# ScalarE schedule between attention and experts: activation-table warm-ups and the order of the early expert weight rounding

A Trainium2 kernel in raw Bass, reviewed for correctness before it was run.

## The reference

~~~python
import numpy as np
import jax
import jax.numpy as jnp
def _softmax(x, axis=-1):
    return jax.nn.softmax(x, axis=axis)
def _gelu(x):
    return jax.nn.gelu(x, approximate=True)
def _silu(x):
    return jax.nn.silu(x)
def _sigmoid(x):
    return jax.nn.sigmoid(x)
def _layernorm(x, axis=-1, eps=1e-05):
    m = jnp.mean(x, axis=axis, keepdims=True)
    v = jnp.var(x, axis=axis, keepdims=True)
    return (x - m) / jnp.sqrt(v + eps)
def _scatter_add(tgt, idx, src, axis=0):
    return tgt.at[idx].add(src)
def _segment_sum(src, seg, n):
    return jax.ops.segment_sum(src, seg, n)
kernel_name = 'mk_xattn_ffn_d1_seqx_r8_134eed'
def setup_inputs(seed: int=0):
    np.random.seed(seed)
    _w = jnp.asarray
    def _rec_inputs():
        import jax
        import jax.numpy as jnp
        _rk = jax.random.key(seed)
        x = -0.0003929 + 0.9999 * jax.random.normal(jax.random.fold_in(_rk, 1), (2, 256, 256), jnp.float32)
        _lenS = 256 - jax.random.randint(jax.random.fold_in(_rk, 7), (2,), 0, max(1, 256 // 4) + 1, jnp.int32)
        _lenS2 = 512 - jax.random.randint(jax.random.fold_in(_rk, 8), (2,), 0, max(1, 512 // 4) + 1, jnp.int32)
        _ctx_2048P = jax.random.normal(jax.random.fold_in(_rk, 11), (2, 16, 256), jnp.float32)
        _ctx_2048c = jax.random.dirichlet(jax.random.fold_in(_rk, 511), 0.3 * jnp.ones((16,), jnp.float32), (2, 512))
        _ctx_2048t = jnp.einsum('bsk,bkd->bsd', _ctx_2048c, _ctx_2048P)
        _ctx_2048t = _ctx_2048t * jax.lax.rsqrt(jnp.mean(jnp.square(_ctx_2048t)) + 1e-12) * 0.953939
        ctx_2048 = -0.000514642 + 1.00011 * (_ctx_2048t + 0.3 * jax.random.normal(jax.random.fold_in(_rk, 611), (2, 512, 256), jnp.float32))
        _validS = jnp.arange(256)[None, :] < _lenS[:, None]
        _validS2 = jnp.arange(512)[None, :] < _lenS2[:, None]
        _causal = jnp.tril(jnp.ones((256, 256), dtype=bool))
        mask_BxSxS2_ff0 = jnp.where(jnp.ones((2, 256, 512), dtype=bool), 0.0, -1000000000.0).astype(jnp.float32)
        return (x, ctx_2048, mask_BxSxS2_ff0)
    x, ctx_2048, mask_BxSxS2_ff0 = _rec_inputs()
    def _L0_xattn_setup():
        import jax, jax.numpy as jnp
        import numpy as np
        NUM_HEADS = 16
        EPS = 1e-08
        def _dyn_quant(x):
            s = jnp.maximum(jnp.max(jnp.abs(x), axis=-1, keepdims=True) / 127.0, EPS)
            q = jnp.clip(jnp.round(x / s), -127.0, 127.0)
            return (q, s)
        def _quant_weight(w):
            s = jnp.maximum(jnp.max(jnp.abs(w), axis=1, keepdims=True) / 127.0, EPS)
            q = jnp.clip(jnp.round(w / s), -127.0, 127.0)
            return (q, s)
        def _w8a8_linear(x, w, b):
            qx, sx = _dyn_quant(x)
            qw, sw = _quant_weight(w)
            y = jnp.einsum('bnc,oc->bno', qx, qw) * (sx * sw[:, 0])
            return y + b
        key = jax.random.key(seed)
        ks = jax.random.split(key, 9)
        B, N, L, C = (2, 512, 64, 256)
        sc = 0.02
        return {'x': jax.random.normal(ks[0], (B, N, C), jnp.float32), 'cond': jax.random.normal(ks[1], (B, L, C), jnp.float32), 'mask': jnp.zeros((B, N, L), jnp.float32), 'wq': jax.random.normal(ks[2], (C, C), jnp.float32) * sc, 'bq': jnp.zeros((C,), jnp.float32), 'wk': jax.random.normal(ks[3], (C, C), jnp.float32) * sc, 'bk': jnp.zeros((C,), jnp.float32), 'wv': jax.random.normal(ks[4], (C, C), jnp.float32) * sc, 'bv': jnp.zeros((C,), jnp.float32), 'wo': jax.random.normal(ks[5], (C, C), jnp.float32) * sc, 'bo': jnp.zeros((C,), jnp.float32)}
    _L0_xattn_all = _L0_xattn_setup()
    _L0_xattn_in = {k: v for k, v in _L0_xattn_all.items() if k in ('wq', 'bq', 'wk', 'bk', 'wv', 'bv', 'wo', 'bo')}
    del _L0_xattn_all
    def _L0_ffn_setup():
        import jax, jax.numpy as jnp
        import numpy as np
        NUM_EXPERTS = 32
        TOP_K = 8
        THRESHOLD = 0.8
        HIDDEN = 256
        INTER = 96
        key = jax.random.key(seed)
        k1, k2, k3, k4 = jax.random.split(key, 4)
        hidden_states = jax.random.normal(k1, (2, 128, HIDDEN), jnp.float32)
        gate_weight = jax.random.normal(k2, (NUM_EXPERTS, HIDDEN), jnp.float32) * 0.02
        gate_up_proj = jax.random.normal(k3, (NUM_EXPERTS, 2 * INTER, HIDDEN), jnp.float32) * 0.02
        down_proj = jax.random.normal(k4, (NUM_EXPERTS, HIDDEN, INTER), jnp.float32) * 0.02
        return {'hidden_states': hidden_states, 'gate_weight': gate_weight, 'gate_up_proj': gate_up_proj, 'down_proj': down_proj}
    _L0_ffn_all = _L0_ffn_setup()
    _L0_ffn_in = {k: v for k, v in _L0_ffn_all.items() if k in ('gate_weight', 'gate_up_proj', 'down_proj')}
    del _L0_ffn_all
    return {'x': x, 'ctx_2048': ctx_2048, 'mask_BxSxS2_ff0': mask_BxSxS2_ff0, 'L0_xattn_wq': _L0_xattn_in['wq'], 'L0_xattn_bq': _L0_xattn_in['bq'], 'L0_xattn_wk': _L0_xattn_in['wk'], 'L0_xattn_bk': _L0_xattn_in['bk'], 'L0_xattn_wv': _L0_xattn_in['wv'], 'L0_xattn_bv': _L0_xattn_in['bv'], 'L0_xattn_wo': _L0_xattn_in['wo'], 'L0_xattn_bo': _L0_xattn_in['bo'], 'L0_ffn_gate_weight': _L0_ffn_in['gate_weight'], 'L0_ffn_gate_up_proj': _L0_ffn_in['gate_up_proj'], 'L0_ffn_down_proj': _L0_ffn_in['down_proj']}
def reference(x, ctx_2048, mask_BxSxS2_ff0, L0_xattn_wq, L0_xattn_bq, L0_xattn_wk, L0_xattn_bk, L0_xattn_wv, L0_xattn_bv, L0_xattn_wo, L0_xattn_bo, L0_ffn_gate_weight, L0_ffn_gate_up_proj, L0_ffn_down_proj):
    import jax
    import jax.numpy as jnp
    def _L0_xattn_ref(x, cond, mask, wq, bq, wk, bk, wv, bv, wo, bo):
        import jax, jax.numpy as jnp
        import numpy as np
        NUM_HEADS = 16
        EPS = 1e-08
        def _dyn_quant(x):
            s = jnp.maximum(jnp.max(jnp.abs(x), axis=-1, keepdims=True) / 127.0, EPS)
            q = jnp.clip(jnp.round(x / s), -127.0, 127.0)
            return (q, s)
        def _quant_weight(w):
            s = jnp.maximum(jnp.max(jnp.abs(w), axis=1, keepdims=True) / 127.0, EPS)
            q = jnp.clip(jnp.round(w / s), -127.0, 127.0)
            return (q, s)
        def _w8a8_linear(x, w, b):
            qx, sx = _dyn_quant(x)
            qw, sw = _quant_weight(w)
            y = jnp.einsum('bnc,oc->bno', qx, qw) * (sx * sw[:, 0])
            return y + b
        B, N, C = x.shape
        L = cond.shape[1]
        H = NUM_HEADS
        D = C // H
        inv_sqrt_d = np.float32(1.0 / np.sqrt(D))
        q = _w8a8_linear(x, wq, bq).reshape(B, N, H, D).transpose(0, 2, 1, 3)
        k = (cond @ wk.T + bk).reshape(B, L, H, D).transpose(0, 2, 1, 3)
        v = (cond @ wv.T + bv).reshape(B, L, H, D).transpose(0, 2, 1, 3)
        scores = jnp.einsum('bhnd,bhld->bhnl', q, k) * inv_sqrt_d + mask[:, None]
        attn = jax.nn.softmax(scores, axis=-1)
        o = jnp.einsum('bhnl,bhld->bhnd', attn, v)
        o = o.transpose(0, 2, 1, 3).reshape(B, N, C)
        return _w8a8_linear(o, wo, bo)
    def _L0_ffn_ref(hidden_states, gate_weight, gate_up_proj, down_proj):
        import jax, jax.numpy as jnp
        import numpy as np
        NUM_EXPERTS = 32
        TOP_K = 8
        THRESHOLD = 0.8
        HIDDEN = 256
        INTER = 96
        B, S, H = hidden_states.shape
        x = hidden_states.reshape(-1, H)
        logits = x @ gate_weight.T
        probs = jax.nn.softmax(logits.astype(jnp.float32), axis=-1).astype(logits.dtype)
        top_vals, top_idx = jax.lax.top_k(probs, TOP_K)
        renorm = top_vals / jnp.clip(jnp.sum(top_vals, axis=-1, keepdims=True), 1e-12)
        cum = jnp.cumsum(renorm, axis=-1)
        num_keep = jnp.minimum(jnp.sum((cum < THRESHOLD).astype(jnp.int32), axis=-1) + 1, TOP_K)
        active = jnp.arange(TOP_K)[None, :] < num_keep[:, None]
        rw = top_vals * active.astype(top_vals.dtype)
        rw = rw / jnp.clip(jnp.sum(rw, axis=-1, keepdims=True), 1e-12)
        combine = jnp.sum(jax.nn.one_hot(top_idx, NUM_EXPERTS, dtype=rw.dtype) * rw[..., None], axis=1)
        def body(acc, params):
            w_gu, w_d, ce = params
            gu = x @ w_gu.T
            g, u = jnp.split(gu, 2, axis=-1)
            h = jax.nn.silu(g) * u
            return (acc + h @ w_d.T * ce[:, None], None)
        out, _ = jax.lax.scan(body, jnp.zeros_like(x), (gate_up_proj, down_proj, combine.T))
        return out.reshape(B, S, H)
    x = x + _L0_xattn_ref(_layernorm(x, axis=-1), ctx_2048, mask_BxSxS2_ff0, L0_xattn_wq, L0_xattn_bq, L0_xattn_wk, L0_xattn_bk, L0_xattn_wv, L0_xattn_bv, L0_xattn_wo, L0_xattn_bo)
    x = x + _L0_ffn_ref(_layernorm(x, axis=-1), L0_ffn_gate_weight, L0_ffn_gate_up_proj, L0_ffn_down_proj)
    return x
_drawn_inputs = setup_inputs
def setup_inputs(seed=0):
    import zlib
    import numpy as np
    out = dict(_drawn_inputs(seed))
    spreads = {'L0_xattn_bq': (0.0, 0.8),
     'L0_xattn_bk': (0.0, 0.8),
     'L0_xattn_bv': (0.0, 0.1),
     'L0_xattn_bo': (0.0, 0.1)}
    factors = {'L0_xattn_wq': 8.0,
     'L0_xattn_wk': 8.0,
     'L0_ffn_gate_weight': 8.0,
     'L0_ffn_gate_up_proj': 8.0,
     'L0_ffn_down_proj': 8.0}
    for name, (base, spread) in spreads.items():
        noise = np.random.default_rng([zlib.crc32(name.encode()), seed]).standard_normal(out[name].shape)
        drawn = base * np.exp(spread * noise) if base else spread * noise
        out[name] = jnp.asarray(drawn.astype(out[name].dtype))
    for name, factor in factors.items():
        out[name] = (out[name] * factor).astype(out[name].dtype)
    return out
~~~

## The kernel before

This version passed the check below.

Parts that the change does not touch are left out, as marked.

~~~python
from contextlib import ExitStack
import concourse.bass as bass
from concourse import mybir
F32 = mybir.dt.float32
F32R = mybir.dt.float32r
BF16 = mybir.dt.bfloat16
ALU = mybir.AluOpType
ACT = mybir.ActivationFunctionType
AX = mybir.AxisListType
P = 128
B, N, L, C = 2, 256, 512, 256
H = 16
D = C // H
TOK = B * N
NT = TOK // P
NTB = N // P
CK = C // P
LC = L // P
HG = 4
G = H // HG
GC = HG * D
E, INTER, TOPK = 32, 96, 8
FT = E * INTER // P
WGU = CK * 2 * P
WRAW = WGU + C
V_BANKS = (7, 4)
V_EARLY = 4
PT_BANKS = (2, 3, 4, 6)
XT_BANKS = (4, 5, 2, 3)
KEEP = 0.8
LN_EPS = 1e-5
Q_EPS = 1e-8
QMAX = 127.0
ROUND = 12582912.0
BIG = 3.0e38
def build(nc, x, ctx_t, mask, wq, bq_t, wk_t, bk_t, wv_t, bv, wo, bo, gate_t, gu_t, down_t, out):
    with ExitStack() as stack:
        def sem(name):
            return stack.enter_context(nc.semaphore(name))
        def sb_in(scope, name, shape, dt=F32):
            return scope.enter_context(nc.sbuf_tensor(name, shape, dt))
        def sb(name, shape, dt=F32):
            return sb_in(stack, name, shape, dt)
        ident = sb("ident", [P, P])
        ident_bf = sb("ident_bf", [P, P], BF16)
        ones_row = sb("ones_row", [1, P])
        act_warm = sb("act_warm", [1, 1])
        hi_lo_sum = sb("hi_lo_sum", [P, GC])
        head_band = sb("head_band", [P, 2, H])
        head_mask = sb("head_mask", [P, H])
        part_col = sb("part_col", [P, 1])
        part_step = sb("part_step", [P, 1])
        expert_of = sb("expert_of", [P, FT * P], BF16)
        part_mod = sb("part_mod", [P, 1])
        expert_sel = sb("expert_sel", [P, FT * P], BF16)
        x_sb = sb("x_sb", [P, NT, C])
        x_bo = x_sb
        x2 = x_sb
        xn = sb("xn", [P, NT, C])
        wo_sb = sb("wo_sb", [P, CK, C])
        woq = sb("woq", [P, CK, C], BF16)
        woq_t = sb("woq_t", [P, CK, C], BF16)
        wq_scale_col = sb("wq_scale_col", [P, G])
        wo_scale_row = sb("wo_scale_row", [1, C])
        wo_scale = sb("wo_scale", [P, C])
        gate_sb = sb("gate_sb", [P, CK, E])
        bq_sb = sb("bq_sb", [P, G])
        bk_sb = sb("bk_sb", [P, CK])
        bo_sb = sb("bo_sb", [P, C])
        ln_stats = sb("ln_stats", [P, 2, NT, 6])
        ln_mv = sb("ln_mv", [P, 2, NT, 2])
        ln_var = sb("ln_var", [P, 2, NT])
        ln_std = sb("ln_std", [P, 2, NT])
        ln_rstd = sb("ln_rstd", [P, 2, NT])
        amax = sb("amax", [P, 4, NT])
        scale = sb("scale", [P, 4, NT])
        rscale = sb("rscale", [P, 4, NT])
        o_max = sb("o_max", [P, 2, NT])
        neg_max = sb("neg_max", [P, NT])
        p_sum = sb("p_sum", [P, NT, H])
        o_sb = sb("o_sb", [P, NT, C])
        ot_sb = sb("ot_sb", [P, TOK])
        r_max = sb("r_max", [P, NT])
        r_sum = sb("r_sum", [P, 3, NT])
        r_p = sb("r_p", [P, NT, E + TOPK])
        r_act = sb("r_act", [P, NT, TOPK])
        r_zero = sb("r_zero", [P, TOPK])
        first = ExitStack()
        def sb(name, shape, dt=F32):
            return sb_in(first, name, shape, dt)
        ctx_sb = sb("ctx_sb", [P, CK, B * L])
        ctx_hi = sb("ctx_hi", [P, CK, B * L], F32R)
        ctx_lo = sb("ctx_lo", [P, CK, B * L], F32R)
        wv_sb = sb("wv_sb", [P, CK, C])
        wv_hi = sb("wv_hi", [P, CK, C], F32R)
        wv_lo = sb("wv_lo", [P, CK, C], F32R)
        bv_sb = sb("bv_sb", [P, C])
        wk_sb = sb("wk_sb", [P, CK, C])
        wk_hi = sb("wk_hi", [P, CK, C], F32R)
        wk_lo = sb("wk_lo", [P, CK, C], F32R)
        wq_sb = sb("wq_sb", [P, CK, C])
        wqq = sb("wqq", [P, CK, C], BF16)
        wqq_t = sb("wqq_t", [P, CK * G, 2, GC], BF16)
        xq = sb("xq", [P, NT, C], BF16)
        xq_t = sb("xq_t", [P, CK, TOK], BF16)
        x_scale_row = sb("x_scale_row", [1, TOK])
        wq_scale_row = sb("wq_scale_row", [1, G, 2, GC])
        first.close()
        w_raw_gu = sb_in(stack, "w_raw_gu", [P, FT, WGU])
        second = ExitStack()
        def sb(name, shape, dt=F32):
            return sb_in(second, name, shape, dt)
        prob = sb("prob", [P, NT, L])
        pt_hi = sb("pt_hi", [P, B, LC, N], F32R)
        pt_lo = sb("pt_lo", [P, B, LC, N], F32R)
        mask_sb = sb("mask_sb", [P, NT, L])
        key = sb("key", [P, G * B * L], F32R)
        val = sb("val", [P, B * LC, H, D])
        val_head = sb("val_head", [P, HG, B * LC, HG * 2 * D], F32R)
        q_hi = sb("q_hi", [P, G * TOK], F32R)
        q_lo = sb("q_lo", [P, G * TOK], F32R)
        qm_hi = sb("qm_hi", [P, TOK], F32R)
        qm_lo = sb("qm_lo", [P, TOK], F32R)
        neg_s = sb("neg_s", [P, NT, L])
        second.close()
        q_f, x_scale_all = neg_s, ot_sb
        def sb(name, shape, dt=F32):
            return sb_in(stack, name, shape, dt)
        w_raw_dn = sb("w_raw_dn", [P, FT, C])
        oq = sb("oq", [P, NT, C], BF16)
        oq_t = sb("oq_t", [P, NT, CK, P], BF16)
        proj = sb("proj", [P, NT, C])
        xn_t = sb("xn_t", [P, CK, TOK])
        xn_hi = sb("xn_hi", [P, CK, TOK], F32R)
        xn_lo = sb("xn_lo", [P, CK, TOK], F32R)
        r_e = sb("r_e", [P, NT, E])
        r_top = sb("r_top", [P, NT, TOPK])
        r_ren = sb("r_ren", [P, NT, TOPK])
        r_cum = sb("r_cum", [P, NT, TOPK])
        r_rw = sb("r_rw", [P, NT, TOPK])
        r_find = sb("r_find", [P, NT, TOPK])
        r_rep = sb("r_rep", [P, NT, E + TOPK])
        comb = sb("comb", [P, NT, E])
        comb3 = sb("comb3", [P, NT, 3, E], BF16)
        comb_part = sb("comb_part", [P, TOK], BF16)
        w_hi_gu = sb("w_hi_gu", [P, 2, WGU], F32R)
        w_lo_gu = sb("w_lo_gu", [P, 2, WGU], F32R)
        w_hi_dn = sb("w_hi_dn", [P, 2, C], F32R)
        w_lo_dn = sb("w_lo_dn", [P, 2, C], F32R)
        silu = sb("silu", [P, 2, TOK])
        gated = sb("gated", [P, 2, TOK])
        hid = sb("hid", [P, 2, TOK])
        hid_hi = sb("hid_hi", [P, 2, TOK], F32R)
        hid_lo = sb("hid_lo", [P, 2, TOK], F32R)
        y_sb = sb("y_sb", [P, NT, C])
        ps = stack.enter_context(nc.psum_tensor("ps", [P, 8, 512], F32))
        def bank(i, n=512, rows=P):
            return ps[0:rows, i, 0:n]
        def bank_bf(i, n):
            return ps[:, i, 0:n // 2].bitcast(BF16)
        loads = ["x", "ctx0", "ctx1", "mask", "wq", "wo", "wk", "wv", "bq", "bk", "bv", "bo", "gate"]
        ld = {n: sem("ld_" + n) for n in loads}
        NGU = 4
        ld_gu = [sem(f"ld_gu{i}") for i in range(NGU)]
        ld_dn = sem("ld_dn")
        names = """ce_mm comb comb_part comb_tp const_ident const_mask const_pad const_sel const_zero
            ctx_hi ctx_lo dn_hi dn_mm dn_split dve_step expd g_mm gated gu_hi gu_split hid hid_hi
            hid_lo k_hi k_lo k_mm lg_exp lg_mm lg_sub o_mm o_read oq oq_t oq_tp ot out_got out_tp p_inv
            pool_step pool_turn pt_hi pt_lo pt_mm pv q_f q_hi q_lo q_mm q_scales q_scales_mm qm rows score
            sel silu sm sm_turn std stored u_mm v_hi v_done v_mm v_sb v_split var w_tp wk_hi wk_lo wo_row
            wo_row_tp wo_sc wo_sc_mm wo_tp woq woq_t wqq wqq_t wv_hi wv_lo x2 x_bo x_row x_row_tp x_scale_mm xn1 xn2 xn_hi xn_lo
            xn_t xn_tp xq xq_t xq_tp y_done y_mm""".split()
        s = {n: sem("s_" + n) for n in names}
        block = stack.enter_context(nc.Block())
        def twice(ap):
            ap = ap.rearrange("p (g c) -> p g c", c=GC)
            return ap.unsqueeze(2).to_broadcast([ap.shape[0], ap.shape[1], 2, GC])
        def group_at(h, width, start, n):
            return bass.ds((h & (H - HG)) * (width // HG) + start, n)
        def at_head(h):
            return bass.ds(h, 1)
        def key_half(i):
            bk, half = i // 2, i % 2
            b, pair = bk // CK, bk % CK
            rows = slice(half * GC, (half + 1) * GC)
            other = slice((1 - half) * GC, (2 - half) * GC)
            at = ((pair * 2 + half) * B + b) * L
            return ps[rows, bk, :], rows, other, slice(at, at + L), bk_sb[rows, pair:pair + 1]
        def pt_bank(t):
            return bank(PT_BANKS[t]).rearrange("p (k n) -> p k n", k=LC)
        def xt_bank(t):
            return bank(XT_BANKS[t], CK * P).rearrange("p (k n) -> p k n", k=CK)
# ... lines 193 to 208 left out
            for half in range(2):
                sp.dma_start(bq_sb[half * GC:(half + 1) * GC, :], bq_t).then_inc(ld["bq"], 16)
            sp.dma_start(bv_sb[:], bv.partition_broadcast(P)).then_inc(ld["bv"], 16)
            sp.dma_start(mask_sb[:], mask.rearrange("b (t p) l -> p (b t) l", p=P)).then_inc(ld["mask"], 16)
            sp.dma_start(wo_sb[:], wo.rearrange("(k p) n -> p k n", p=P)).then_inc(ld["wo"], 16)
            sp.dma_start(bo_sb[:], bo.partition_broadcast(P)).then_inc(ld["bo"], 16)
            sp.dma_start(gate_sb[:], gate_t.rearrange("(k p) n -> p k n", p=P)).then_inc(ld["gate"], 16)
            sp.wait_ge(s["v_done"], B * LC)
            sp.wait_ge(s["k_lo"], G * B)
            sp.wait_ge(s["q_lo"], G)
            for i in range(NGU):
                cut = slice(i * FT // NGU, (i + 1) * FT // NGU)
                sp.dma_start(w_raw_gu[:, cut, :], gu_t[:, cut, :]).then_inc(ld_gu[i], 16)
            sp.wait_ge(s["pv"], H * B)
            sp.dma_start(w_raw_dn[:], down_t).then_inc(ld_dn, 16)
            for t in range(NT):
                sp.wait_ge(s["y_done"], t + 1)
                sp.dma_start(out_dram[:, t, :], y_sb[:, t, :]).then_inc(s["stored"], 16)
            sp.wait_ge(s["stored"], 16 * NT)
        @block.gpsimd
        def _(pool):
            g = nc.gpsimd
            n = [0]
            def step(ins):
                n[0] += 1
                ins.then_inc(s["pool_step"], 1)
                pool.wait_ge(s["pool_step"], n[0])
            step(g.memset(ident[:], 0.0))
            g.affine_select(out=ident[:], in_=ident[:], compare_op=ALU.not_equal, fill=1.0, base=0,
                            pattern=[[-1, P]], channel_multiplier=1).then_inc(s["const_ident"], 1)
            pool.wait_ge(s["const_ident"], 1)
            g.tensor_copy(ident_bf[:], ident[:]).then_inc(s["const_ident"], 1)
            g.memset(ones_row[:], 1.0).then_inc(s["const_ident"], 1)
            step(g.memset(head_band[:], 1.0))
            band = head_band[:].rearrange("p d (a h) -> p d a h", h=HG)
            step(g.affine_select(out=band, in_=band, compare_op=ALU.is_ge, fill=0.0, base=0,
                                 pattern=[[-GC, 2], [0, G], [-D, HG]], channel_multiplier=1))
            step(g.affine_select(out=band, in_=band, compare_op=ALU.is_ge, fill=0.0, base=D - 1,
                                 pattern=[[GC, 2], [0, G], [D, HG]], channel_multiplier=-1))
            g.tensor_tensor(head_mask[:], head_band[:, 0, :], head_band[:, 1, :], ALU.add).then_inc(s["const_mask"], 1)
            eye = ident[:].rearrange("p (h a d) -> p h a d", h=HG, a=2)
            g.tensor_tensor(hi_lo_sum[:].rearrange("p (h d) -> p h d", h=HG), eye[:, :, 0, :], eye[:, :, 1, :],
                            ALU.add).then_inc(s["const_mask"], 1)
            def low(lo, full, hi, done):
                g.tensor_tensor(lo, full, fr(hi), ALU.subtract).then_inc(s[done], 1)
            pool.wait_ge(s["wk_hi"], 1)
            low(wk_lo[:], wk_sb[:], wk_hi[:], "wk_lo")
            for b in range(B):
                for k in range(CK):
                    pool.wait_ge(s["ctx_hi"], b + 1)
                    at = slice(b * L, (b + 1) * L)
                    low(ctx_lo[:, k, at], ctx_sb[:, k, at], ctx_hi[:, k, at], "ctx_lo")
            pool.wait_ge(s["wv_hi"], 1)
            low(wv_lo[:], wv_sb[:], wv_hi[:], "wv_lo")
            g.memset(fr(val_head[:]), 0.0).then_inc(s["const_zero"], 1)
            g.memset(r_zero[:], 0.0)
            g.memset(r_act[:], 1.0)
            g.memset(r_p[:], -1.0).then_inc(s["const_pad"], 1)
            def value_out(i):
                pool.wait_ge(s["v_sb"], i + 1)
                g.tensor_tensor(val[:, i], val[:, i],
                                bv_sb[:].rearrange("p (h d) -> p h d", h=H), ALU.add).then_inc(s["v_done"], 1)
            pool.wait_ge(s["const_mask"], 1)
            def mask_query(h, m):
                wait(pool, "score", h * NT + (2 * m + 2 - NT))
                pool.sem_inc(s["pool_turn"], 1)
                cols = slice(m * 2 * P, (m + 1) * 2 * P)
                hm = head_mask[:, bass.ds(h, 1)].to_broadcast([P, 2 * P])
                for qm, q in ((qm_hi, q_hi), (qm_lo, q_lo)):
                    ins = g.tensor_tensor(qm[:, cols], fr(q[:, group_at(h, TOK, m * 2 * P, 2 * P)]), hm, ALU.mult)
                ins.then_inc(s["qm"], 1)
            pool.wait_ge(s["q_lo"], 1)
            for m in range(NT // 2):
                mask_query(0, m)
            pool.wait_ge(ld["bv"], 16)
            for i in range(V_EARLY):
                value_out(i)
            def split_values(h, hh):
                wait(pool, "pv", h * B + (B - HG * B))
                wait(pool, "v_hi", h + (1 - HG))
                pool.sem_inc(s["pool_turn"], 1)
                v = val[:, :, bass.ds(h, 1), :].squeeze(2)
                lo = (hh * 2 + 1) * D
                hi_cols = val_head[:, hh, :, lo - D:lo]
                g.tensor_copy(hi_cols, v).then_inc(s["v_hi"], 1)
                pool.wait_ge(s["v_hi"], h + 1)
                pool.sem_inc(s["pool_turn"], 1)
                g.tensor_tensor(val_head[:, hh, :, lo:lo + D], v, fr(hi_cols), ALU.subtract).then_inc(s["v_split"], 1)
            mask_query(1, 0)
            for i in range(V_EARLY, B * LC - 1):
                value_out(i)
            mask_query(1, 1)
            value_out(B * LC - 1)
            pool.wait_ge(s["v_done"], B * LC)
            pool.wait_ge(s["const_zero"], 1)
            for hh in range(HG):
                if hh >= 2:
                    for m in range(NT // 2):
                        mask_query(hh, m)
                split_values(hh, hh)
            pool.wait_ge(s["q_lo"], G)
            with pool.Fori(1, G) as gr:
                for hh in range(HG):
                    for m in range(NT // 2):
                        mask_query(gr * HG + hh, m)
                    split_values(gr * HG + hh, hh)
            pool.wait_ge(ld["x"], 16)
            pool.wait_ge(ld["bo"], 16)
            g.tensor_tensor(x_bo[:], x_sb[:], bo_sb[:].unsqueeze(1).to_broadcast([P, NT, C]), ALU.add).then_inc(s["x_bo"], 1)
            step(g.iota(expert_of[:], pattern=[[1, E], [0, INTER]], base=0, channel_multiplier=0,
                        allow_small_or_imprecise_dtypes=True))
            step(g.iota(part_col[:], pattern=[[0, 1]], base=0, channel_multiplier=1,
                        allow_small_or_imprecise_dtypes=True))
            step(g.tensor_scalar(part_mod[:], part_col[:], 32.0, -32.0, ALU.is_ge, ALU.mult))
            step(g.tensor_tensor(part_mod[:], part_mod[:], part_col[:], ALU.add))
            step(g.tensor_scalar(part_step[:], part_col[:], 64.0, -32.0, ALU.is_ge, ALU.mult))
            g.tensor_tensor(part_mod[:], part_mod[:], part_step[:], ALU.add).then_inc(s["const_sel"], 1)
            def lo_gu(j, sl):
                pool.wait_ge(s["gu_hi"], j + 1)
                pool.sem_inc(s["pool_turn"], 1)
                low(w_lo_gu[:, sl, :], w_raw_gu[:, bass.ds(j, 1), :].squeeze(1), w_hi_gu[:, sl, :], "gu_split")
            def lo_dn(j, sl):
                pool.wait_ge(s["dn_hi"], j + 1)
                pool.sem_inc(s["pool_turn"], 1)
                low(w_lo_dn[:, sl, :], w_raw_dn[:, bass.ds(j, 1), :].squeeze(1), w_hi_dn[:, sl, :], "dn_split")
            lo_gu(0, 0)
            pool.wait_ge(s["x_bo"], 1)
            for t in range(NT):
                pool.wait_ge(s["o_read"], t + 1)
                g.tensor_tensor(x2[:, t, :], proj[:, t, :], x_bo[:, t, :], ALU.add).then_inc(s["x2"], 1)
            lo_gu(1, 1)
            with pool.Fori(1, FT // 2) as i:
                for sl in range(2):
                    lo_gu(i * 2 + sl, sl)
                    lo_dn(i * 2 + (sl - 2), sl)
            lo_dn(FT - 2, 0)
            lo_dn(FT - 1, 1)
        @block.scalar
        def _(act):
            a = nc.scalar
            dram = lambda w: w.rearrange("(k p) n -> p k n", p=P)
            act.dma_start(wk_sb[:], dram(wk_t)).then_inc(ld["wk"], 16)
            act.dma_start(wq_sb[:], dram(wq)).then_inc(ld["wq"], 16)
            act.dma_start(wv_sb[:], dram(wv_t)).then_inc(ld["wv"], 16)
            act.wait_ge(s["const_ident"], 3)
            a.activation(act_warm[:], ones_row[:, 0:1], ACT.Sqrt)
            act.wait_ge(ld["wk"], 16)
            a.copy(wk_hi[:], wk_sb[:]).then_inc(s["wk_hi"], 1)
            act.wait_ge(s["var"], 1)
            a.activation(ln_std[:, 0, :], ln_var[:, 0, :], ACT.Sqrt).then_inc(s["std"], 1)
            act.wait_ge(ld["ctx0"], 16)
            a.copy(ctx_hi[:, :, 0:L], ctx_sb[:, :, 0:L]).then_inc(s["ctx_hi"], 1)
            act.wait_ge(ld["ctx1"], 16)
            a.copy(ctx_hi[:, :, L:2 * L], ctx_sb[:, :, L:2 * L]).then_inc(s["ctx_hi"], 1)
            act.wait_ge(ld["wv"], 16)
            a.copy(wv_hi[:], wv_sb[:]).then_inc(s["wv_hi"], 1)
            act.wait_ge(s["x_row_tp"], 1)
            a.copy(x_scale_row[:], bank(5, TOK, 1)).then_inc(s["x_row"], 1)
            act.wait_ge(ld["bk"], 16)
            def key_hi(i):
                acc, rows, _, cols, bias = key_half(i)
                act.wait_ge(s["k_mm"], i // 2 + 1)
                a.activation(key[rows, cols], acc, ACT.Identity, bias=bias).then_inc(s["k_hi"], 1)
            for i in range(2 * CK * B):
                key_hi(i)
            act.wait_ge(s["w_tp"], 1)
            a.activation(wq_scale_row[:], twice(ps[0:1, 5, C:2 * C]), ACT.Identity, scale=float(D) ** -0.5).then_inc(s["rows"], 1)
            act.wait_ge(s["xq_tp"], 1)
            a.copy(xq_t[:].rearrange("p k n -> p (k n)"), bank_bf(4, CK * TOK)).then_inc(s["xq_t"], 1)
            act.wait_ge(s["x_scale_mm"], 1)
            a.copy(x_scale_all[:], bank(6)).then_inc(s["q_scales"], 1)
            a.activation(act_warm[:], ones_row[:, 0:1], ACT.Exp)
            def value_out(i):
                act.wait_ge(s["v_mm"], i + 1)
                a.copy(val[:, i].rearrange("p h d -> p (h d)"), bank(V_BANKS[i % 2], C)).then_inc(s["v_sb"], 1)
            act.wait_ge(s["q_scales_mm"], 1)
            a.copy(wq_scale_col[:], bank(5, G)).then_inc(s["q_scales"], 1)
            value_out(0)
            value_out(1)
            for i in range(G):
                act.wait_ge(s["q_f"], i + 1)
                a.activation(q_hi[:, i * TOK:(i + 1) * TOK], q_f[:, i, :], ACT.Identity,
                             bias=bq_sb[:, i:i + 1]).then_inc(s["q_hi"], 1)
            for i in range(2, V_EARLY):
                value_out(i)
            def exponent(h, t):
                n = h * NT + t
                act.wait_ge(s["sm"], n + 1)
                wait(act, "pt_mm", n - 3)
                a.activation(prob[:, t, :], neg_s[:, t, :], ACT.Exp, bias=neg_max[:, t:t + 1],
                             scale=-1.0, accum_out=p_sum[:, t, at_head(h)]).then_inc(s["expd"], 1)
            def transposed_hi(h, t):
                n = h * NT + t
                act.wait_ge(s["pt_mm"], n + 1)
                wait(act, "pv", h * B + (t // NTB - 1))
                a.copy(pt_cols(pt_hi, t), pt_bank(t)).then_inc(s["pt_hi"], 1)
            def move_out(gr):
                act.wait_ge(s["pv"], gr * (HG * B) + HG * B)
                a.copy(ot_sb[:], bank(5)).then_inc(s["ot"], 1)
            def group(gr, first=False):
                for hh in range(HG):
                    h = gr * HG + hh
                    for t in range(NT):
                        if hh == 1 and t == 2 and not first:
                            move_out(gr - 1)
                        if t == 3:
                            transposed_hi(h, 0)
                        elif not (first and hh == 0):
                            transposed_hi(h - 1, t + 1)
                        exponent(h, t)
                        if first and hh == 0 and V_EARLY + t < B * LC:
                            value_out(V_EARLY + t)
            group(0, True)
            with act.Fori(1, G) as gr:
                group(gr)
            for t in (1, 2, 3):
                transposed_hi(H - 1, t)
            move_out(G - 1)
            def hi_gu(j, sl):
                wait(act, "u_mm", j - 1)
                a.copy(w_hi_gu[:, sl, :], w_raw_gu[:, bass.ds(j, 1), :].squeeze(1)).then_inc(s["gu_hi"], 1)
            def hi_dn(j, sl):
                wait(act, "dn_mm", j - 1)
                a.copy(w_hi_dn[:, sl, :], w_raw_dn[:, bass.ds(j, 1), :].squeeze(1)).then_inc(s["dn_hi"], 1)
            act.wait_ge(s["pv"], H * B)
            act.wait_ge(s["wo_tp"], 1)
            a.copy(woq_t[:].rearrange("p k n -> p (k n)"), bank_bf(2, CK * C)).then_inc(s["woq_t"], 1)
            act.wait_ge(s["wo_row_tp"], 1)
            a.copy(wo_scale_row[:], bank(3, C, 1)).then_inc(s["wo_row"], 1)
            act.wait_ge(ld_gu[0], 16)
            hi_gu(0, 0)
            act.wait_ge(s["wo_sc_mm"], 1)
            a.copy(wo_scale[:], bank(4, C)).then_inc(s["wo_sc"], 1)
            for t in range(NT):
                act.wait_ge(s["oq_tp"], t + 1)
                a.copy(oq_t[:, t].rearrange("p k n -> p (k n)"), bank_bf(t % 2, CK * P)).then_inc(s["oq_t"], 1)
            act.wait_ge(s["var"], 2)
            a.activation(ln_std[:, 1, :], ln_var[:, 1, :], ACT.Sqrt).then_inc(s["std"], 1)
            for t in range(NT):
                act.wait_ge(s["xn_tp"], t + 1)
                at = slice(t * P, (t + 1) * P)
                a.copy(xn_t[:, :, at], xt_bank(t)).then_inc(s["xn_t"], 1)
                a.copy(xn_hi[:, :, at], xt_bank(t)).then_inc(s["xn_hi"], 1)
            hi_gu(1, 1)
            act.wait_ge(s["lg_sub"], 1)
            a.activation(r_e[:], r_e[:], ACT.Exp).then_inc(s["lg_exp"], 1)
            a.activation(act_warm[:], ones_row[:, 0:1], ACT.Silu)
            for q in (*ld_gu, ld_dn):
                act.wait_ge(q, 16)
            def silu_of(j, sl):
                act.wait_ge(s["g_mm"], j + 1)
                wait(act, "gated", j - 1)
                a.activation(silu[:, sl, :], bank(sl), ACT.Silu).then_inc(s["silu"], 1)
            def hidden_hi(j, sl):
                act.wait_ge(s["hid"], j + 1)
                wait(act, "dn_mm", j - 1)
                a.copy(hid_hi[:, sl, :], hid[:, sl, :]).then_inc(s["hid_hi"], 1)
            def expert_step(j, sl):
                hi_gu(j + 1, 1 - sl)
                hi_dn(j - 1, 1 - sl)
                silu_of(j, sl)
                hidden_hi(j - 1, 1 - sl)
            hi_dn(0, 0)
            silu_of(0, 0)
            hi_gu(2, 0)
            silu_of(1, 1)
            hi_dn(1, 1)
            hi_gu(3, 1)
            silu_of(2, 0)
            act.wait_ge(s["comb_tp"], 1)
            a.copy(comb_part[0:3 * E, :], bank_bf(7, TOK)[0:3 * E, :]).then_inc(s["comb_part"], 1)
            hi_gu(4, 0)
            hidden_hi(0, 0)
            hidden_hi(1, 1)
            hi_dn(2, 0)
            silu_of(3, 1)
            hidden_hi(2, 0)
            with act.Fori(2, FT // 2 - 1) as i:
                for sl in range(2):
                    expert_step(i * 2 + sl, sl)
            expert_step(FT - 2, 0)
            hi_dn(FT - 2, 0)
            hidden_hi(FT - 2, 0)
            silu_of(FT - 1, 1)
            hi_dn(FT - 1, 1)
            hidden_hi(FT - 1, 1)
        @block.vector
        def _(dve):
            v = nc.vector
            n = [0]
            def mark(ins):
                n[0] += 1
                ins.then_inc(s["dve_step"], 1)
                return n[0]
            def after(count):
                dve.wait_ge(s["dve_step"], count)
            def layer_norm(src, i):
                for t in range(NT):
                    if i:
                        dve.wait_ge(s["x2"], t + 1)
                    c = mark(v.bn_stats(ln_stats[:, i, t, :], src[:, t, :]))
                after(c)
                for t in range(NT):
                    c = mark(v.bn_aggr(ln_mv[:, i, t, :], ln_stats[:, i, t, :]))
                after(c)
                v.tensor_scalar(ln_var[:, i, :], ln_mv[:, i, :, 1], LN_EPS, None, ALU.add).then_inc(s["var"], 1)
                dve.wait_ge(s["std"], i + 1)
                after(mark(v.reciprocal(ln_rstd[:, i, :], ln_std[:, i, :])))
                for t in range(NT):
                    v.tensor_scalar(xn[:, t, :], src[:, t, :], ln_mv[:, i, t, 0:1], ln_rstd[:, i, t:t + 1],
                                    ALU.subtract, ALU.mult).then_inc(s["xn2" if i else "xn1"], 1)
            def quantise(src, i, tiles, dst, done, amax_found=False):
                if not amax_found:
                    after(mark(v.tensor_reduce(amax[:, i, 0:tiles], src, AX.X, ALU.max, apply_absolute_value=True)))
                after(mark(v.tensor_scalar(scale[:, i, 0:tiles], amax[:, i, 0:tiles], 1.0 / QMAX, Q_EPS, ALU.mult, ALU.max)))
                after(mark(v.reciprocal(rscale[:, i, 0:tiles], scale[:, i, 0:tiles])))
                for pair in range(0, tiles, 2):
                    ts = (pair, pair + 1)
                    c = [mark(v.tensor_scalar(src[:, t, :], src[:, t, :], rscale[:, i, t:t + 1], QMAX, ALU.mult, ALU.min)) for t in ts]
                    for k, t in enumerate(ts):
                        after(c[k])
                        c[k] = mark(v.tensor_scalar(src[:, t, :], src[:, t, :], -QMAX, ROUND, ALU.max, ALU.add))
                    for k, t in enumerate(ts):
                        after(c[k])
                        v.tensor_scalar(dst[:, t, :], src[:, t, :], ROUND, None, ALU.subtract).then_inc(s[done], 1)
            def key_lo(i):
                acc, rows, other, cols, bias = key_half(i)
                dve.wait_ge(s["k_hi"], i + 1)
                v.scalar_tensor_tensor(key[other, cols], acc, bias, fr(key[rows, cols]),
                                       ALU.add, ALU.subtract).then_inc(s["k_lo"], 1)
            def query(i):
                dve.wait_ge(s["q_mm"], i + 1)
                if i == 0:
                    dve.wait_ge(s["q_scales"], 2)
                v.scalar_tensor_tensor(q_f[:, i, :], bank(i), wq_scale_col[:, i:i + 1], x_scale_all[:],
                                       ALU.mult, ALU.mult).then_inc(s["q_f"], 1)
            def query_lo(i):
                dve.wait_ge(s["q_hi"], i + 1)
                at = slice(i * TOK, (i + 1) * TOK)
                v.scalar_tensor_tensor(q_lo[:, at], q_f[:, i, :], bq_sb[:, i:i + 1], fr(q_hi[:, at]),
                                       ALU.add, ALU.subtract).then_inc(s["q_lo"], 1)
            dve.wait_ge(ld["x"], 16)
            layer_norm(x_sb, 0)
            dve.wait_ge(s["xn1"], NT)
            quantise(xn[:], 0, NT, xq, "xq")
            dve.wait_ge(ld["wq"], 16)
            quantise(wq_sb[:], 1, CK, wqq, "wqq")
            dve.wait_ge(ld["bq"], 32)
            after(mark(v.tensor_scalar(bq_sb[:], bq_sb[:], float(D) ** -0.5, None, ALU.mult)))
            for i in range(G * B):
                if i == 4:
                    dve.wait_ge(s["rows"], 1)
                    v.tensor_copy(wqq_t[:], twice(bank_bf(5, CK * C))).then_inc(s["wqq_t"], 1)
                key_lo(i)
            query(0)
            query(1)
            query_lo(0)
            for i in range(2, G):
                query(i)
            for i in range(1, G):
                query_lo(i)
            dve.wait_ge(ld["mask"], 16)
            def add_mask(h, t):
                n = h * NT + t
                dve.wait_ge(s["score"], n + 1)
                wait(dve, "expd", n - 3)
                dve.sem_inc(s["sm_turn"], 1)
                v.tensor_tensor_reduce(neg_s[:, t, :], bank(t % 2), mask_sb[:, t, :], -1.0, BIG, ALU.add, ALU.min,
                                       neg_max[:, t:t + 1]).then_inc(s["sm"], 1)
            def transposed_lo(h, t):
                n = h * NT + t
                dve.wait_ge(s["pt_hi"], n + 1)
                hi = pt_cols(pt_hi, t)
                v.tensor_tensor(pt_cols(pt_lo, t), pt_bank(t), fr(hi), ALU.subtract).then_inc(s["pt_lo"], 1)
            def gather_out(gr):
                dve.wait_ge(s["expd"], (gr + 1) * (HG * NT))
                sums = p_sum[:, :, bass.ds(gr * HG, HG)]
                v.reciprocal(sums, sums).then_inc(s["p_inv"], 1)
                dve.wait_ge(s["p_inv"], gr + 1)
                dve.wait_ge(s["out_tp"], gr + 1)
                dve.sem_inc(s["sm_turn"], 1)
                dst = o_sb[:, :, bass.ds(gr * GC, GC)].rearrange("p t (h d) -> p t h d", d=D)
                v.tensor_tensor(dst, bank(7, NT * GC).rearrange("p (t h d) -> p t h d", t=NT, d=D),
                                sums.unsqueeze(3).to_broadcast([P, NT, HG, D]), ALU.mult).then_inc(s["out_got"], 1)
            def group(gr, first=False):
                for hh in range(HG):
                    h = gr * HG + hh
                    for t in range(NT):
                        add_mask(h, t)
                        if first and hh == 0 and t == 1:
                            dve.wait_ge(ld["wo"], 16)
                            quantise(wo_sb[:], 2, CK, woq, "woq")
# ... lines 601 to 704 left out
        def _(pe):
# ... lines 706 to 745 left out
            pe.wait_ge(s["x_row"], 1)
            mm(bank(6), ones_row[:], x_scale_row[:], start=True, stop=True).then_inc(s["x_scale_mm"], 1)
            pe.wait_ge(s["xq"], NT)
            transposes(bank_bf(4, CK * TOK).rearrange("p (k n) -> p k n", k=CK), xq, NT).then_inc(s["xq_tp"], 1)
# ... lines 750 to 760 left out
            for i in range(G):
                ins = mm(ps[:, 5, i:i + 1], wq_scale_row[:, i].rearrange("p a c -> p (a c)"), ones_row[:, 0:1], start=True, stop=True)
            ins.then_inc(s["q_scales_mm"], 1)
            for i in range(G):
# ... lines 765 to 851 left out
            pe.wait_ge(s["wo_row"], 1)
            mm(bank(4, C), ones_row[:], wo_scale_row[:], start=True, stop=True).then_inc(s["wo_sc_mm"], 1)
            pe.wait_ge(s["wo_sc"], 1)
            for t in range(NT):
# ... lines 856 to 930 left out
def kernel(**inputs):
# ... lines 932 to 955 left out
    args = [nc.dram_tensor(k, v.shape, mybir.dt.from_np(v.dtype), kind="ExternalInput").ap() for k, v in arrays.items()]
    out = nc.dram_tensor("out_0", (B, N, C), F32, kind="ExternalOutput").ap()
# ... lines 958 to 960 left out
~~~

## The change

The change takes work off ScalarE's critical path around the second layer norm and the router. The high part of gate/up weight tile 1 is now rounded right after the square root, while the vector and tensor engines prepare the normalised transposes. A dummy Exp after the transposed copies loads the exponential table before the router logits arrive. The scratch tensor for dummy activations grows to four columns so that each warm-up has its own cell.

~~~diff
--- before.py
+++ after.py
@@ -43,9 +43,9 @@
             return sb_in(stack, name, shape, dt)
         ident = sb("ident", [P, P])
         ident_bf = sb("ident_bf", [P, P], BF16)
         ones_row = sb("ones_row", [1, P])
-        act_warm = sb("act_warm", [1, 1])
+        act_warm = sb("act_warm", [1, 4])
         hi_lo_sum = sb("hi_lo_sum", [P, GC])
         head_band = sb("head_band", [P, 2, H])
         head_mask = sb("head_mask", [P, H])
         part_col = sb("part_col", [P, 1])
@@ -350,9 +350,9 @@
             act.dma_start(wk_sb[:], dram(wk_t)).then_inc(ld["wk"], 16)
             act.dma_start(wq_sb[:], dram(wq)).then_inc(ld["wq"], 16)
             act.dma_start(wv_sb[:], dram(wv_t)).then_inc(ld["wv"], 16)
             act.wait_ge(s["const_ident"], 3)
-            a.activation(act_warm[:], ones_row[:, 0:1], ACT.Sqrt)
+            a.activation(act_warm[:, 0:1], ones_row[:, 0:1], ACT.Sqrt)
             act.wait_ge(ld["wk"], 16)
             a.copy(wk_hi[:], wk_sb[:]).then_inc(s["wk_hi"], 1)
             act.wait_ge(s["var"], 1)
             a.activation(ln_std[:, 0, :], ln_var[:, 0, :], ACT.Sqrt).then_inc(s["std"], 1)
@@ -376,9 +376,9 @@
             act.wait_ge(s["xq_tp"], 1)
             a.copy(xq_t[:].rearrange("p k n -> p (k n)"), bank_bf(4, CK * TOK)).then_inc(s["xq_t"], 1)
             act.wait_ge(s["x_scale_mm"], 1)
             a.copy(x_scale_all[:], bank(6)).then_inc(s["q_scales"], 1)
-            a.activation(act_warm[:], ones_row[:, 0:1], ACT.Exp)
+            a.activation(act_warm[:, 1:2], ones_row[:, 0:1], ACT.Exp)
             def value_out(i):
                 act.wait_ge(s["v_mm"], i + 1)
                 a.copy(val[:, i].rearrange("p h d -> p (h d)"), bank(V_BANKS[i % 2], C)).then_inc(s["v_sb"], 1)
             act.wait_ge(s["q_scales_mm"], 1)
@@ -443,17 +443,18 @@
                 act.wait_ge(s["oq_tp"], t + 1)
                 a.copy(oq_t[:, t].rearrange("p k n -> p (k n)"), bank_bf(t % 2, CK * P)).then_inc(s["oq_t"], 1)
             act.wait_ge(s["var"], 2)
             a.activation(ln_std[:, 1, :], ln_var[:, 1, :], ACT.Sqrt).then_inc(s["std"], 1)
+            hi_gu(1, 1)
             for t in range(NT):
                 act.wait_ge(s["xn_tp"], t + 1)
                 at = slice(t * P, (t + 1) * P)
                 a.copy(xn_t[:, :, at], xt_bank(t)).then_inc(s["xn_t"], 1)
                 a.copy(xn_hi[:, :, at], xt_bank(t)).then_inc(s["xn_hi"], 1)
-            hi_gu(1, 1)
+            a.activation(act_warm[:, 2:3], ones_row[:, 0:1], ACT.Exp)
             act.wait_ge(s["lg_sub"], 1)
             a.activation(r_e[:], r_e[:], ACT.Exp).then_inc(s["lg_exp"], 1)
-            a.activation(act_warm[:], ones_row[:, 0:1], ACT.Silu)
+            a.activation(act_warm[:, 3:4], ones_row[:, 0:1], ACT.Silu)
             for q in (*ld_gu, ld_dn):
                 act.wait_ge(q, 16)
             def silu_of(j, sl):
                 act.wait_ge(s["g_mm"], j + 1)
~~~

## The check

The check is the build for the chip, then a run in the instruction-level simulator with its race detector on. The run must end, and the outputs must be finite and agree with the reference within bounds. The ways it can end:

A. it passes
B. a data race: two accesses to the same memory (SBUF, PSUM or DRAM) that nothing orders, a PSUM bank conflict among them
C. a semaphore race: a wait that different increments can meet, or an increment or clear that is not ordered with a wait and can change what the wait sees
D. deadlock or hang: instructions wait on each other for ever, whether the build finds the cycle, the simulator stops, or the run times out
E. NaN or inf turns up in an output or on the way
F. wrong values: finite, but they differ from the reference by more than the check allows
G. a read of memory that was never written or still holds another tile's data, or an access out of bounds
H. the build refuses the kernel: no space, an operand or instruction that the hardware rules do not allow, or a check of the builder such as low-precision accumulation
I. the chip stops the program with an error

## The review, before the run

**Moved `hi_gu(1, 1)`, memory.** This is the riskiest part. `w_hi_gu` is allocated after `second.close()`, so it lies over attention buffers, and the call no longer sits behind the four `xn_tp` waits.

Counting bytes per partition from the start of `second`, `prob`, `pt_hi`, `pt_lo` and `mask_sb` take 32768 and `key` takes 16384, so `val` starts at 49152. In the later scope, `w_raw_dn` through `comb_part` also sum to 49152. Slot 1 of `w_hi_gu` is therefore 51200–53248, which is `val[:, 2]` and `val[:, 3]`.

The last readers of `val` are Pool's `split_values` instructions, whose final subtract increments `v_split`. PE's value products follow, and ScalarE passes `act.wait_ge(s["pv"], H * B)` well before the new position. Slot 0 also lies inside `val` and was already written after that same wait.

The new position also follows `act.wait_ge(s["var"], 2)`. That wait needs every `x2`, and so the whole output projection. The removed `xn_tp` ordering protected nothing in this range. No other live tensor of the later scope shares these bytes.

**Moved `hi_gu(1, 1)`, source.** It reads `w_raw_gu[:, 1, :]`. Each of the four loads covers FT/NGU = 6 tiles, so `act.wait_ge(ld_gu[0], 16)` covers tiles 0 to 5. That wait precedes `hi_gu(0, 0)`, hence this call too.

**Semaphore `gu_hi`.** ScalarE is the only incrementer and the order of tiles is unchanged. Tiles 0 to 4 come before the loop, `expert_step` for j = 4..21 adds 5..22, and `expert_step(FT - 2, 0)` adds 23. That makes 24 increments for FT = 24.

Pool's `lo_gu(0, 0)` waits for 1 before its `x2` additions, and the second increment now follows `var` = 2, which needs those additions. The earlier increment therefore still cannot overtake the first wait. `lo_gu(1, 1)` waits for 2 after the additions and only finds it satisfied sooner.

**Deadlock.** `hi_gu(1, 1)` calls `wait(act, "u_mm", 0)`, as before, and zero matmuls are needed. It now stands ahead of the `xn_t` copies but waits for nothing downstream of them. The new Exp has no wait of its own. It delays only ScalarE, and `lg_sub` comes from VectorE after data that ScalarE has already issued.

**Warm-ups.** All four read `ones_row[:, 0:1]`, written by Pool before `const_ident` reaches 3, which ScalarE waits for at the start. Nothing shown rewrites it. Input and output are both [1, 1]. The destinations are columns 0, 1, 2 and 3 of `act_warm`, which nothing reads. Separate cells remove the former write-after-write on one cell. No value is used, and exp(1) is finite.

**Activation tables.** The Trainium skill, "ScalarE: Activation LUTs", says that the compiler back end places a load before each activation that needs one. A warm-up can therefore move a switch but not leave the wrong set active. The order is Sqrt, copies, Exp, the real Exp, then Silu. The real Exp on `r_e` still sits behind `lg_sub`.

**Space and alignment.** `act_warm` grows by 12 bytes per partition. The peak is about 37.6 kB persistent, 49152 for `w_raw_gu` and 102400 for `second`. That is roughly 189 kB, below the usable size of about 208 KiB given by the Trainium skill's "SBUF — State Buffer". The growth of 12 bytes keeps every fp32 and bf16 operand aligned to its element. The overlaps between scopes are unchanged.

**PSUM.** The moved copy and the new Exp touch no bank. The `xt_bank` reads keep their waits and their order, and are only delayed by one copy of 512 elements per partition.

**Numerics.** The same operations run on the same data, so rounding and accumulation are unchanged.

**Least trusted place.** The early write to slot 1 of `w_hi_gu` over old `val` deserves the least trust. The PE code is not shown, so the chain `v_split` to `pv` is inferred, but slot 0 already relies on the same chain in the version that passed.

Chances: A 94%, B 2.5%, C 1%, D 0.5%, E 0.3%, F 0.7%, G 0.4%, H 0.5%, I 0.1%.

Forecast: A

## The result

The version passed the check.

## An earlier try

An earlier version of this change failed with a data race:

~~~text
RaceCondition: Single-core race (core 0)
WRITE(act_warm) without proper synchronization with prior op WRITE(act_warm) which is Activation instruction #186, but this WRITE is only synchronized with Activation instructions through #185.
Prior Instruction I-978 : ACT Activation out=[dt.float32@act_warm_set:[[1, 1], [1, 1]]] in=[dt.float32@ones_row_set:[[128, 1], [1, 1]], 0, 1, 0] func=ActivationFunctionType.Exp 
Current Instruction I-981 : ACT Activation out=[dt.float32@act_warm_set:[[1, 1], [1, 1]]] in=[dt.float32@ones_row_set:[[128, 1], [1, 1]], 0, 1, 0] func=ActivationFunctionType.Silu 
~~~

From that version to this one:

~~~diff
--- before.py
+++ after.py
@@ -38,19 +38,19 @@
         def sem(name):
             return stack.enter_context(nc.semaphore(name))
         def sb_in(scope, name, shape, dt=F32):
             return scope.enter_context(nc.sbuf_tensor(name, shape, dt))
         def sb(name, shape, dt=F32):
             return sb_in(stack, name, shape, dt)
         ident = sb("ident", [P, P])
         ident_bf = sb("ident_bf", [P, P], BF16)
         ones_row = sb("ones_row", [1, P])
-        act_warm = sb("act_warm", [1, 1])
+        act_warm = sb("act_warm", [1, 4])
         hi_lo_sum = sb("hi_lo_sum", [P, GC])
         head_band = sb("head_band", [P, 2, H])
         head_mask = sb("head_mask", [P, H])
         part_col = sb("part_col", [P, 1])
         part_step = sb("part_step", [P, 1])
         expert_of = sb("expert_of", [P, FT * P], BF16)
         part_mod = sb("part_mod", [P, 1])
         expert_sel = sb("expert_sel", [P, FT * P], BF16)
         x_sb = sb("x_sb", [P, NT, C])
@@ -345,19 +345,19 @@
             lo_dn(FT - 1, 1)
         @block.scalar
         def _(act):
             a = nc.scalar
             dram = lambda w: w.rearrange("(k p) n -> p k n", p=P)
             act.dma_start(wk_sb[:], dram(wk_t)).then_inc(ld["wk"], 16)
             act.dma_start(wq_sb[:], dram(wq)).then_inc(ld["wq"], 16)
             act.dma_start(wv_sb[:], dram(wv_t)).then_inc(ld["wv"], 16)
             act.wait_ge(s["const_ident"], 3)
-            a.activation(act_warm[:], ones_row[:, 0:1], ACT.Sqrt)
+            a.activation(act_warm[:, 0:1], ones_row[:, 0:1], ACT.Sqrt)
             act.wait_ge(ld["wk"], 16)
             a.copy(wk_hi[:], wk_sb[:]).then_inc(s["wk_hi"], 1)
             act.wait_ge(s["var"], 1)
             a.activation(ln_std[:, 0, :], ln_var[:, 0, :], ACT.Sqrt).then_inc(s["std"], 1)
             act.wait_ge(ld["ctx0"], 16)
             a.copy(ctx_hi[:, :, 0:L], ctx_sb[:, :, 0:L]).then_inc(s["ctx_hi"], 1)
             act.wait_ge(ld["ctx1"], 16)
             a.copy(ctx_hi[:, :, L:2 * L], ctx_sb[:, :, L:2 * L]).then_inc(s["ctx_hi"], 1)
             act.wait_ge(ld["wv"], 16)
@@ -371,19 +371,19 @@
                 a.activation(key[rows, cols], acc, ACT.Identity, bias=bias).then_inc(s["k_hi"], 1)
             for i in range(2 * CK * B):
                 key_hi(i)
             act.wait_ge(s["w_tp"], 1)
             a.activation(wq_scale_row[:], twice(ps[0:1, 5, C:2 * C]), ACT.Identity, scale=float(D) ** -0.5).then_inc(s["rows"], 1)
             act.wait_ge(s["xq_tp"], 1)
             a.copy(xq_t[:].rearrange("p k n -> p (k n)"), bank_bf(4, CK * TOK)).then_inc(s["xq_t"], 1)
             act.wait_ge(s["x_scale_mm"], 1)
             a.copy(x_scale_all[:], bank(6)).then_inc(s["q_scales"], 1)
-            a.activation(act_warm[:], ones_row[:, 0:1], ACT.Exp)
+            a.activation(act_warm[:, 1:2], ones_row[:, 0:1], ACT.Exp)
             def value_out(i):
                 act.wait_ge(s["v_mm"], i + 1)
                 a.copy(val[:, i].rearrange("p h d -> p (h d)"), bank(V_BANKS[i % 2], C)).then_inc(s["v_sb"], 1)
             act.wait_ge(s["q_scales_mm"], 1)
             a.copy(wq_scale_col[:], bank(5, G)).then_inc(s["q_scales"], 1)
             value_out(0)
             value_out(1)
             for i in range(G):
                 act.wait_ge(s["q_f"], i + 1)
@@ -444,22 +444,22 @@
                 a.copy(oq_t[:, t].rearrange("p k n -> p (k n)"), bank_bf(t % 2, CK * P)).then_inc(s["oq_t"], 1)
             act.wait_ge(s["var"], 2)
             a.activation(ln_std[:, 1, :], ln_var[:, 1, :], ACT.Sqrt).then_inc(s["std"], 1)
             hi_gu(1, 1)
             for t in range(NT):
                 act.wait_ge(s["xn_tp"], t + 1)
                 at = slice(t * P, (t + 1) * P)
                 a.copy(xn_t[:, :, at], xt_bank(t)).then_inc(s["xn_t"], 1)
                 a.copy(xn_hi[:, :, at], xt_bank(t)).then_inc(s["xn_hi"], 1)
-            a.activation(act_warm[:], ones_row[:, 0:1], ACT.Exp)
+            a.activation(act_warm[:, 2:3], ones_row[:, 0:1], ACT.Exp)
             act.wait_ge(s["lg_sub"], 1)
             a.activation(r_e[:], r_e[:], ACT.Exp).then_inc(s["lg_exp"], 1)
-            a.activation(act_warm[:], ones_row[:, 0:1], ACT.Silu)
+            a.activation(act_warm[:, 3:4], ones_row[:, 0:1], ACT.Silu)
             for q in (*ld_gu, ld_dn):
                 act.wait_ge(q, 16)
             def silu_of(j, sl):
                 act.wait_ge(s["g_mm"], j + 1)
                 wait(act, "gated", j - 1)
                 a.activation(silu[:, sl, :], bank(sl), ACT.Silu).then_inc(s["silu"], 1)
             def hidden_hi(j, sl):
                 act.wait_ge(s["hid"], j + 1)
                 wait(act, "dn_mm", j - 1)
~~~

## Which parts matter

Each of these was run through the same check:

- the change without its part at lines 47 to 47 (from `act_warm = sb("act_warm", [1, 1])`) of the kernel before: was refused by the build ("IndexError: slice (Some(1), Some(2), None) for dimension 1 is out of range [0, 1] for [1, 1] /   line 959, in kernel: build(nc, *args, out) /   line 346, in build: @block.scalar")
- the change without its part at lines 354 to 354 (from `a.activation(act_warm[:], ones_row[:, 0:1], ACT.Sqrt)`) of the kernel before: was refused by the build ("AssertionError: activation free size mismatch: AP[0] has 4 elements per partition, AP[1] has 1 elements per partition /   line 959, in kernel: build(nc, *args, out) /   line 346, in build: @block.scalar")
- the change without its part at lines 380 to 380 (from `a.activation(act_warm[:], ones_row[:, 0:1], ACT.Exp)`) of the kernel before: was refused by the build ("AssertionError: activation free size mismatch: AP[0] has 4 elements per partition, AP[1] has 1 elements per partition /   line 959, in kernel: build(nc, *args, out) /   line 346, in build: @block.scalar")

## Why

**The warm-up cells.** The earlier try decides this. It already had `hi_gu(1, 1)` moved up and the added Exp, but `act_warm` was one element. The detector refused the Silu write because its order reached Activation instructions only through #185, and the Exp warm-up was #186.

The code shows why. `a.activation(act_warm[:], ones_row[:, 0:1], ACT.Exp)` carries no `then_inc`, so nothing can wait for it directly. ScalarE's next wait, `act.wait_ge(s["lg_sub"], 1)`, depends on work already issued, not on the warm-up. The real Exp increments `lg_exp`, but ScalarE waits on nothing that follows from it before Silu. Program order on one engine did not satisfy the detector.

In the version that passed, Exp writes `act_warm[:, 2:3]` and Silu writes `act_warm[:, 3:4]`. Each cell is written once, outside every `Fori`, and nothing shown reads it. There is no second access left to order.

The kernel before wrote one cell three times and passed. There, Sqrt, Exp and Silu were far apart. Between each pair ScalarE issued later instructions with increments and waited on engines that consumed them. The message's wording "through #185" suggests that a wait covering a later Activation also covers earlier ones; this is an inference.

**The shape edits belong together.** With `[1, 1]` kept, the slice `1:2` gives the `IndexError`. With `[1, 4]` and a warm-up still writing `act_warm[:]`, the build reports 4 elements against 1. Two cells, one for the added Exp and one for its neighbour, would seem to suffice, but this was not run.

**The moved `hi_gu(1, 1)`, destination.** Summing the tensors of each scope puts slot 1 of `w_hi_gu` at bytes 51200–53248 of the shared region, over `val[:, 2]` and `val[:, 3]`. The last readers of `val` are Pool's `split_values`. Before the call ScalarE passes `act.wait_ge(s["pv"], H * B)` and then `act.wait_ge(s["var"], 2)`, so the `xn_tp` waits it now precedes were not what protected those bytes. The PE link from `v_split` to `pv` lies in lines left out. `move_out(G - 1)` already waits for the same count of `pv`; placing the call ahead of both waits would drop that cover; not run.

**The Pool write that moves with it.** An earlier second increment of `gu_hi` also lets `lo_gu(1, 1)` write slot 1 of `w_lo_gu` earlier, at 55296–57344, over `val[:, 6]` and `val[:, 7]`. Pool has already passed `lo_gu(0, 0)`, whose wait for `gu_hi` of 1 lies behind ScalarE's `pv` wait, so the same order covers it.

**Source and counts.** `act.wait_ge(ld_gu[0], 16)` covers tiles 0 to 5 and precedes both early calls. In the lines shown, ScalarE alone increments `gu_hi`, in the same tile order: 5 before the loop, 18 in it (j = 4 to 21), and 1 in `expert_step(FT - 2, 0)`, which makes 24 for `FT` = 24.

**Deadlock.** The moved call waits on `u_mm` with the value 0, as before. It stands ahead of the `xn_t` copies but needs nothing made from them.

**Not settled.** The move alone, the added Exp alone, and separate columns without either were not run. The earlier try stopped at its first race, so only the passing run speaks for what follows. No timing is shown, so whether the schedule is faster is open.

## On a chip

The pass does not show that the warm-up Exp hides a table load on a chip: the Trainium skill, "ScalarE: Activation LUTs", says that the compiler back end places the loads and that each switch costs about 2.66 µs. Whether a second unordered write to a cell that nothing reads would do harm on a chip is also open; nothing shown tests it.

## The review in hindsight

The forecast was right. Its deciding step on the new instruction was "The destinations are columns 0, 1, 2 and 3 of `act_warm`, which nothing reads. Separate cells remove the former write-after-write on one cell." That is the edit that turned the earlier race into a pass.

The review did not work out which pair needed the separation. The added Exp has no increment, and only `lg_sub` is waited on before Silu, so those two writes would collide on one cell. Its least trusted place was slot 1 of `w_hi_gu`, while the earlier try failed on `act_warm`.

One consequence of the move was passed over. Of `lo_gu(1, 1)` the review said that it "only finds it satisfied sooner". That also moves Pool's write to slot 1 of `w_lo_gu` earlier, over `val[:, 6]` and `val[:, 7]`. The `pv` wait behind `lo_gu(0, 0)` closes it, but the review did not say so.

The byte offsets, the 24 increments and the `ld_gu[0]` coverage all hold.

## What to carry to other kernels

A dummy instruction still writes memory: when one is added, check its output against the previous and next write to the same bytes, because order on one engine did not count for the race detector here. For an instruction without an increment, check whether a wait before the next access depends on the completion of a later instruction on the same engine's datapath; that such a wait covers it is inferred here, and what passed was a cell of its own for each dummy output that nothing reads. When the scratch tensor is widened, slice every use, since the build compares the sizes of output and input.
